# A change to a kernel

A Trainium2 kernel in raw Bass. Each change is traced through the code before it is run; then its result is given, and at the end why.

## The inputs

From the reference program:

~~~python
kernel_name = 'mk_adaln_d2_jaxref_r8_0a8568'
~~~

The reference program's inputs, by name, type and shape:

~~~text
L0_attn_x: float32 [8, 512, 128]
L0_attn_ddlerp_w: float32 [128, 128]
L0_attn_mix_r: float32 [128]
L0_attn_mix_k: float32 [128]
L0_attn_mix_v: float32 [128]
L0_attn_mix_g: float32 [128]
L0_attn_mix_w: float32 [128]
L0_attn_r_w: float32 [128, 128]
L0_attn_k_w: float32 [128, 128]
L0_attn_v_w: float32 [128, 128]
L0_attn_g_w: float32 [128, 128]
L0_attn_w_w: float32 [128, 128]
L0_attn_out_w: float32 [128, 128]
L0_attn_gn_weight: float32 [128]
L0_attn_gn_bias: float32 [128]
L0_ffn_ln_scale: float32 [128]
L0_ffn_ln_bias: float32 [128]
L0_ffn_gate_w: float32 [8, 128]
L0_ffn_Wg: float32 [8, 128, 256]
L0_ffn_Wu: float32 [8, 128, 256]
L0_ffn_Wd: float32 [8, 256, 128]
L0_ffn_sWg: float32 [128, 256]
L0_ffn_sWu: float32 [128, 256]
L0_ffn_sWd: float32 [256, 128]
L0_c: float32 [8, 128]
L0_wmod: float32 [128, 768]
L1_attn_pos_emb: float32 [1024, 128]
L1_attn_global_memory: float32 [1, 64, 128]
L1_attn_conv_w: float32 [128, 128, 4]
L1_attn_conv_b: float32 [128]
L1_attn_gate_w: float32 [256, 128]
L1_attn_gate_b: float32 [128]
L1_attn_out_w: float32 [128, 128]
L1_attn_out_b: float32 [128]
L1_ffn_Wgate: float32 [128, 8]
L1_ffn_bgate: float32 [8]
L1_ffn_W1: float32 [8, 128, 256]
L1_ffn_b1: float32 [8, 256]
L1_ffn_W2: float32 [8, 128, 256]
L1_ffn_b2: float32 [8, 256]
L1_ffn_Wg: float32 [8, 256, 256]
L1_ffn_bg: float32 [8, 256]
L1_ffn_Wl: float32 [8, 256, 256]
L1_ffn_bl: float32 [8, 256]
L1_ffn_W3: float32 [8, 256, 128]
L1_ffn_b3: float32 [8, 128]
L1_c: float32 [8, 128]
L1_wmod: float32 [128, 768]
~~~

## The kernel

This version passes the check below. Parts that the changes do not touch are left out, as marked.

~~~python
from contextlib import ExitStack
import concourse.bass as bass
from concourse import mybir
F32 = mybir.dt.float32
I32 = mybir.dt.int32
U32 = mybir.dt.uint32
ALU = mybir.AluOpType
ACT = mybir.ActivationFunctionType
AX = mybir.AxisListType.X
P = 128
NB, T = 8, 512
NT = T // P
H, DH = 16, 8
E, F = 8, 256
FC = F // P
WIN = 64
G = 64
HG = 4
NHG = H // HG
QD = HG * DH
CAP = NB * T + P
MAXB = 2 * NB * T // P + E
YPAD = 2 * NB * T
ROW = P + 2
# ... lines 25 to 32 left out
C_ID, C_CEN, C_AVG, C_ONE, C_TRI, C_HEAD, C_IOTA = 0, P, 2 * P, 3 * P, 4 * P, 5 * P, 5 * P + H
# ... lines 34 to 36 left out
NC = C_BLK + MAXB
W_DD, W_R, W_K, W_V, W_G, W_W, W_O = range(7)
M_GA, M_SB, M_CB, M_GB = range(4)
def build(nc, io):
    nc.disable_value_cache = True
    with ExitStack() as ctx:
        def sb(name, shape, dt=F32):
            return ctx.enter_context(nc.sbuf_tensor(name, shape, dt))
        def sem(name):
            return ctx.enter_context(nc.semaphore(name))
        psum = ctx.enter_context(nc.psum_tensor("bank", [P, 8, 512], F32))
        bank = [psum[:, i, :] for i in range(8)]
        consts = sb("consts", [P, NC])
        ident, center, avg = consts[:, C_ID:C_ID + P], consts[:, C_CEN:C_CEN + P], consts[:, C_AVG:C_AVG + P]
# ... lines 51 to 80 left out
        gtT = sb("gtT", [P, 2 * G])
        x = sb("x", [P, NT, P])
        X = x[:, :, :]
# ... lines 84 to 95 left out
        expT_l = [e.rearrange("p g n -> p (g n)").rearrange("p (t h k q) -> p t h k q", t=2, k=2, q=WIN) for e in expT]
        w0d_rows = w0d[:, :, :, :].rearrange("p a c n -> p (a c n)").rearrange("p (a n) -> p a n", n=T)
        lgT = [rows[:, 3:5, :], w0d_rows[:, 0:2, :]]
        oT = w0d_rows[:, 2, :]
        xhf = w0d_rows[:, 3, :].rearrange("p (t d) -> p t d", t=NT)
        h2T1 = rows[:, 8, :]
        xTs = [hT[:, 1:T + 1], wsh[:, :]]
# ... lines 103 to 106 left out
        gmk = [rows[:, 9 + i, :].rearrange("p (r k) -> p r k", r=HG) for i in range(2)]
        negmax = rows[:, 11, :]
        maxg = rows[:, 5, :].rearrange("p (t c) -> p t c", t=NT)
# ... lines 110 to 113 left out
        mods = region[0:NB, 8:12, :].rearrange("b (l x) n -> b l x n", l=2)[:, :, 0, :].rearrange("b l (k d) -> b l k d", k=4)
# ... lines 115 to 141 left out
        srt, ex = sb("srt", [P, NT, E]), sb("ex", [P, NT, E])
# ... lines 143 to 159 left out
        nrm = hh[:, 1, :].rearrange("p (l w t h c) -> p l w t h c", l=2, w=2, t=2, c=DH)
        maxl = sb("maxl", [P, NT, P])
        values_g = sb("values_g", [P, NHG, HG * (QD + DH)])
        ones_g = sb("ones_g", [P, HG * (QD + DH)])
        values_l = sb("values_l", [P, NT, H // 2, 2 * DH + 1])
        mask4, mask32 = sb("mask4", [P, HG]), sb("mask32", [P, QD])
        negmask, anymask = sb("negmask", [P, HG]), sb("anymask", [P, 1])
        pick_g, pick_l = sb("pick_g", [P, HG, P]), sb("pick_l", [P, WIN])
# ... lines 168 to 182 left out
        class Semaphores(dict):
            def __missing__(self, name):
                assert name in names, name
                self[name] = sem(name)
# ... lines 187 to 193 stand in the diff
            shape = list(ap.shape)
            shape[axis] = n
            return ap.to_broadcast(shape)
        loads = [(consts[:, :], io["consts"]), (vecs[:, :], io["vecs"]), (cT[:, :, :], io["cT"]),
# ... lines 198 to 207 left out
        xsrc, xres = rows_of(io["x"]), rows_of(io["xres"])
# ... lines 209 to 212 left out
        xout = io["out"].rearrange("b (t p) d -> b p t d", p=P)
        SCAT = 2 * NT * 16
        TAB_STEPS, Q_STEPS, MOD_STEPS = 17, 12, 6
# ... lines 216 to 222 stand in the diff
            return b * PV_STEPS + HG * (r // 2 + 1) if r < HG else b * PV_STEPS + 2 * HG + 2
# ... lines 224 to 235 stand in the diff
                body(i * 2 + (l * PASSES + 1), i, 1, False)
            body((l + 1) * PASSES - 1, PASSES // 2, 0, True)
        def experts_from(engine, l, g, h, halves):
            n = (g - l * PASSES) * 2 * HB + h * HB
            ap = tab[0:1, 1, n:n + halves * HB] if isinstance(n, int) else tab[0:1, 1, bass.ds(n, halves * HB)]
            ex = nc.values_load_multi_w_load_instructions(ap, engines=[engine], min_val=0, max_val=E - 1,
# ... lines 242 to 258 left out
        def settled(eng):
            eng.sem_inc(S["settled"], 1)
# ... lines 261 to 266 left out
        def _(sp):
# ... lines 268 to 308 left out
            def one(ap, b):
                return ap[b:b + 1] if isinstance(b, int) else ap[bass.ds(b, 1)]
            def load_a(b):
                sp.dma_start(xa, one(xsrc, b).squeeze(0)).then_inc(S["load_a"], 16)
            def front(b, p):
                pass
            def step(i, p, units, prev, nxt, prev2):
# ... lines 316 to 341 left out
            def load_front(b):
                sp.dma_start(xf, one(xres, b).squeeze(0)).then_inc(S["load_f"], 16)
                sp.dma_start(yin, one(yres, b).squeeze(0)).then_inc(S["load_f"], 16)
                sp.dma_start(mgb, one(io["mods"][0, :, M_GB * P:(M_GB + 1) * P], b).squeeze(0).partition_broadcast(P)).then_inc(S["load_f"], 16)
            def store_front(b):
                sp.wait_ge(S["c_x0"], b * 3 + 3)
                settled(sp)
# ... lines 349 to 374 stand in the diff
                       (gball, io["mods"][1, :, M_GB * P:(M_GB + 1) * P].partition_broadcast(P))]
                      + [(xall[:, b, :, :], xres[b]) for b in range(NB)])
# ... lines 377 to 383 left out
        Xf = X.rearrange("p t d -> p (t d)")
        @block.vector
        def _(v):
# ... lines 387 to 395 left out
            def router(layer, b, eps, half):
# ... lines 397 to 422 left out
                V.tensor_tensor(ex[:, :, :], srt[:, :, :], bc(srt[:, :, 0], E, 2), ALU.subtract).then_inc(S["r_sorted"], 1)
# ... lines 424 to 437 left out
            def place(layer, b):
                s = S["q_f"]
                n = [0]
                def link(ins):
# ... lines 442 to 449 stand in the diff
                for t in range(NT):
                    link(V.tensor_tensor(base[:, t + 1, :], base[:, t, :], totals[:, t, :], ALU.add))
                link(V.tensor_tensor(pos[:, :, :], ranks, base[:, 0:NT, :], ALU.add))
# ... lines 453 to 462 left out
            def tables(layer):
# ... lines 464 to 470 left out
                nbf, cum, one = tnb[:, 0, :], tnb[:, 1, :], tnb[:, 2, :]
# ... lines 472 to 490 left out
            def experts(l):
                def m(x):
                    return S["m_" + x]
                def first(h):
# ... lines 495 to 516 left out
                def last(h):
# ... lines 518 to 620 left out
            def gate(b, p):
                v.wait_ge(S["a_tg"], b + 1)
                V.scalar_tensor_tensor(out=gss[p], in0=tg, scalar=1.0, in1=bank[2][:, :], op0=ALU.add,
                                       op1=ALU.mult).then_inc(S["a_gs"], 1)
# ... lines 625 to 679 left out
            def front(b, p):
                stats_first(b)
                shift(b)
                lerp(b)
                lerp_rv(b, p)
                gate(b, p)
            def step(i, p, units, prev, nxt, prev2):
# ... lines 687 to 732 left out
            def add_front(b, p):
                v.wait_ge(S["load_f"], 48 * b + 48)
                add_experts(b, "c_x0", xf, mgb)
            def stats_front(b, p):
                ln_stats(xf, "ln1_st", b + NB, statsf, mvf)
            def positions(b, p):
                v.wait_ge(S["c_hT"], b + 1)
                V.tensor_tensor(xTs[p], xTs[p], posT[:, :], ALU.add).then_inc(S["c_xT"], 1)
            def global_keys(b, p):
                v.wait_ge(S["c_comp"], b + 1)
# ... lines 743 to 756 stand in the diff
                    v.wait_ge(S[f"c_pv{r % 2}"], pv_count(b, r))
                V.reciprocal(recg, bank[7]).then_inc(S["c_rec"], 1)
                v.wait_ge(S["c_rec"], b * REC_STEPS + 1)
# ... lines 760 to 766 stand in the diff
                v.wait_ge(S["c_rec"], b * REC_STEPS + l + 2)
                for a in range(2):
                    half = slice(a * WIN, (a + 1) * WIN)
                    V.tensor_tensor(nrm[half, l, :, :, :, :].rearrange("p w t h c -> p w (t h) c"), pv[half, :, :, a * DH:(a + 1) * DH],
                                    bc(recl[half, :, :], DH, 3), ALU.mult).then_inc(S["c_nl"], 1)
            def mix(b, p):
                v.wait_ge(S["c_tm"], b + 1)
# ... lines 774 to 777 left out
                V.scalar_tensor_tensor(out=oT, in0=eT, scalar=0.5, in1=lgT[p][:, 0, :], op0=ALU.mult,
                                       op1=ALU.add).then_inc(S["c_oT"], 1)
# ... lines 780 to 786 stand in the diff
                v.wait_ge(S["c_xh2"], 4 * b + 4)
                v.wait_ge(S["pay_free"], NB + b + 1)
# ... lines 789 to 835 stand in the diff
            V.memset(ones_g[:, :].rearrange("p (r x) -> p r x", x=QD + DH)[:, :, 0:DH], 1.0).then_inc(S["prep_v"], 1)
            v.wait_ge(S["prep_v"], MASKS - 5)
            V.tensor_copy(pick_g[:, :, :], bc(mask32[:, 0:HG], P, 2)).then_inc(S["prep_v"], 1)
            V.tensor_scalar(negmask[:, :], mask32[:, 0:HG], -1.0, None, ALU.mult).then_inc(S["prep_v"], 1)
            V.tensor_reduce(anymask[:, :], mask32[:, 0:HG], axis=AX, op=ALU.max).then_inc(S["prep_v"], 1)
# ... lines 841 to 847 stand in the diff
            for b in range(NB):
                v.wait_ge(S[f"load_y{b // 2}"], 32)
                add_experts(b, "f_x", xall[:, b, :, :], gball[:, b, :], yall[:, b, :, :, :])
        @block.gpsimd
        def _(p):
# ... lines 853 to 866 left out
            def scatter(l, b, k):
                if k == 0:
                    p.wait_ge(S["a_h2" if l == 0 else "c_h2"], 2 * b + 2)
                    p.wait_ge(S["q_f"], (b + l * NB) * Q_STEPS + Q_STEPS)
                else:
                    p.wait_ge(S["copied"], b + l * NB + 1)
                settled(p)
                for t in range(NT):
                    p.indirect_dma_start(io["slots"], bass.IndirectOffsetOnAxis(ap=slot[:, k, t:t + 1], axis=0),
                                         pay[:, k, t, :], None).then_inc(S["scattered"], 16)
            def scattered(l, b):
                p.wait_ge(S["scattered"], (b + l * NB) * SCAT + SCAT)
                p.sem_inc(S["pay_free"], 1)
# ... lines 880 to 903 left out
            def front(b, p_):
                norm_first(b)
                decay(b, p_)
            def step(i, p_, units, prev, nxt, prev2):
# ... lines 908 to 934 left out
            def norm_front(b, q):
                ln_scale("ln1_st", "ln1_rs", b + NB, vepsf, mvf, rstdf)
                normalise("c_xh1", b, xhf, xf, mvf, rstdf)
            def local_keys(b, q):
                p.wait_ge(S["c_xT"], b + 1)
                G_.tensor_tensor(xmk[q][:, 0, :], xTs[q], mask4[:, 0:1].to_broadcast([P, T]), ALU.mult).then_inc(S["c_xm"], 1)
                for r in range(1, HG):
                    G_.tensor_scalar(xmk[q][:, r, :], xTs[q], mask4[:, r:r + 1], None, ALU.mult).then_inc(S["c_xm"], 1)
            def gated_out(b):
                p.wait_ge(S["load_k"], 32 * b + 32)
                G_.tensor_tensor(owg[:, :], wo1[:, :], mrow[:, M_GA, :], ALU.mult).then_inc(S["c_owg"], 1)
                G_.tensor_tensor(obg[:, :], outb[:, :], mrow[0:1, M_GA, :], ALU.mult).then_inc(S["c_owg"], 1)
            def difference(b, q):
# ... lines 948 to 970 stand in the diff
        @block.scalar
        def _(a):
            A = nc.scalar
            a.wait_ge(S["load_w"], 16 * len(loads))
            for l in range(2):
                A.activation(siluc[:, l, :], cT[:, l, :], ACT.Silu).then_inc(S["silu_c"], 1)
# ... lines 977 to 980 left out
            def col(l, k, b):
                return modT[:, l, k, b:b + 1] if isinstance(b, int) else modT[:, l, k, bass.ds(b, 1)]
# ... lines 983 to 1011 left out
            def front(b, p):
                modulate_first(b)
                decide(b)
                key(b, p)
                decay(b, p)
                gate_tanh(b)
            def step(i, p, units, prev, nxt, prev2):
# ... lines 1019 to 1051 left out
            def experts(l):
# ... lines 1053 to 1062 left out
                def gate(h, k):
                    if l == 0:
                        a.wait_ge(m("up"), num(h, k) + 1)
                        A.activation(bG[:, k, :], bank[k][:, 0:F], ACT.Silu).then_inc(m("g"), 1)
                    else:
                        a.wait_ge(m("s2"), num(h, k) - L1 + 1)
                        A.activation(bG[:, k, :], bS[:, k, 0:F], ACT.Silu).then_inc(m("g"), 1)
                def weigh(h, k):
# ... lines 1071 to 1074 left out
                    src = bank[7][:, k * P:(k + 1) * P] if l == 0 else bYb[:, k, :]
# ... lines 1076 to 1139 left out
                    z_T((0, 1))
                passes(a, l, body)
# ... lines 1142 to 1148 stand in the diff
            def local_values(b):
                a.wait_ge(S["c_va_t"], 2 * b + 1)
                for k in range(2):
                    A.activation(values_l[:, :, :, k * DH:(k + 1) * DH],
                                 bank[6].rearrange("p (t k h c) -> p k t h c", t=NT, k=2, c=DH)[:, k, :, :, :], ACT.Copy).then_inc(S["c_va"], 1)
# ... lines 1154 to 1160 stand in the diff
            def less_max_local(b):
                a.wait_ge(S["c_max_t"], 2 * b + 2)
                for r in range(HG):
                    A.activation(negmax_l[:, r, :], bank[4], ACT.Copy, scale=negmask[:, r:r + 1]).then_inc(S["c_neg"], 1)
            def exps(b, k, first):
                a.wait_ge(S["c_E"], b * E_STEPS + (NHG * (k + 1) if k < HG else NHG * HG + 2 * NHG * (k - HG + 1)))
                if k >= 2:
                    a.wait_ge(S[f"c_pv{k % 2}"], pv_count(b, k - 2))
                elif not first:
                    a.wait_ge(S[f"c_pv{k}"], pv_count(b - 1, HG + k))
                for g in range(NHG):
                    if k < HG:
                        A.activation(expT[k % 2][:, g, :], bank[g], ACT.Exp, scale=SCALE).then_inc(S["c_exp"], 1)
                    else:
                        A.activation(expT_l[k % 2][:, :, g % 2 * HG:(g % 2 + 1) * HG, g // 2, :],
# ... lines 1176 to 1221 stand in the diff
        @block.tensor
        def _(t_):
            M = nc.tensor.matmul
            def tile(i):
                return slice(i * P, (i + 1) * P)
            def transposes(out_bank, src):
                for t in range(NT):
                    ins = nc.tensor.transpose(out_bank[:, tile(t)], src[:, t, :], ident)
                return ins
            def project(out, src, layer):
                for t in range(NT):
                    ins = M(out[:, tile(t)], src[:, tile(t)], owg[:, :], start=True, stop=layer == 0)
                    if layer == 1:
                        ins = M(out[:, tile(t)], ones1[:, :], obg[:, :], start=False, stop=True)
                return ins
            def logits(layer, h2T=h2T):
                for t in range(NT):
                    ins = M(bank[ROUTE_BANK[layer]][:, t * E:(t + 1) * E], h2T[:, tile(t)], gatec[:, layer, :], start=True, stop=True)
                return ins
# ... lines 1241 to 1248 stand in the diff
            M(bank[7][:, 0:E], avg, gatetmp[:, :], start=True, stop=True)
            M(bank[7][:, E:2 * E], lnb_bc, gate0[:, :], start=True, stop=True)
# ... lines 1251 to 1255 left out
            for l in range(2):
                M(bank[l][0:NB, 0:3 * P], siluc[:, l, :], wmod[:, l, 2 * P:5 * P], start=True, stop=True)
                M(bank[l][0:NB, 3 * P:4 * P], siluc[:, l, :], wmod[:, l, 5 * P:6 * P], start=True, stop=True).then_inc(S["mod_mm"], 1)
# ... lines 1259 to 1274 left out
            def gate(b):
                mixed(b, bank[2], W_G, 1, "a_g")
# ... lines 1277 to 1293 left out
            def front(b, p):
                first_T(b)
                decide(b)
                key(b)
                decay(b)
                gate(b)
# ... lines 1300 to 1302 left out
            def step(i, p, units, prev, nxt, prev2):
# ... lines 1304 to 1462 left out
                    z_turn((0, 1))
                passes(t_, l, body)
# ... lines 1465 to 1509 stand in the diff
            def max_T(b, src, out, count):
                t_.wait_ge(S["c_mx"], b * UNITS + count)
# ... lines 1512 to 1530 stand in the diff
                    for t in range(2):
                        for w in range(2):
                            toks = slice((2 * l + t) * P + w * WIN, (2 * l + t) * P + (w + 1) * WIN)
                            for g in range(NHG):
                                out = bank[g][w * WIN:(w + 1) * WIN, t * 2 * P:(t + 1) * 2 * P]
                                if bias:
                                    ins = M(out, pick_l[heads(g), :], negmax_l[heads(g), :, toks], start=False, stop=True, skip_group_check=True)
# ... lines 1538 to 1543 stand in the diff
                    t_.wait_ge(S["c_exp"], b * UNITS + r * NHG + g + 1)
                    M(bank[6][heads(g), :], values_g[:, g, r * QD:(r + 1) * QD], expT[r % 2][:, g, :], start=r == 0, stop=r == HG - 1)
# ... lines 1546 to 1654 stand in the diff
def kernel(**inputs):
    import numpy as np
# ... lines 1657 to 1660 left out
    ins = {}
# ... lines 1662 to 1702 left out
    io = {n: nc.dram_tensor("in_" + n, a.shape, F32, kind="ExternalInput").ap() for n, a in ins.items()}
    io["out"] = nc.dram_tensor("out_x", (NB, T, P), F32, kind="ExternalOutput").ap()
    io["xres"] = nc.dram_tensor("xres", (NB, T, P), F32, kind="Internal").ap()
    io["mods"] = nc.dram_tensor("mods", (2, NB, 4 * P), F32, kind="Internal").ap()
    io["slots"] = nc.dram_tensor("slots", (E * CAP + E * P, ROW), F32, kind="Internal").ap()
    io["y"] = nc.dram_tensor("y", (YPAD + 2 * E * P, P), F32, kind="Internal").ap()
# ... lines 1709 to 1711 left out
~~~

## The check

Each version is built for the chip and then run in the instruction-level simulator with its race detector on. The run must end, and the outputs must be finite and agree with the reference within bounds. A version can fail by a data race, a semaphore race, a deadlock, NaN or inf, wrong values, a read of memory that it has not written, or a refusal by the build. The simulator fills memory that was never written with NaN and refuses most reads of bytes that still belong to an earlier tile.

## Change 1, to the kernel above

~~~diff
--- before.py
+++ after.py
@@ -187,7 +187,7 @@
                 return self[name]
         S = Semaphores()
         R_STEPS = (19, 18)
-        ROUTE_BANK = (6, 1)
+        ROUTE_BANK, RANK_BANK = (6, 6), (6, 7)
         block = ctx.enter_context(nc.Block())
         def bc(ap, n, axis):
             ap = ap.unsqueeze(axis)
@@ -216,7 +216,9 @@
         SCALE = float(DH) ** -0.5
         SG, SL = NT * NHG, 2 * NHG
         UNITS = SG + SL
-        RING = (2, 3, 4, 5, 0, 1)
+        BANK_G = (4, 5, 4, 5, 4, 5, 4, 5, 5, 4, 5, 4, 4, 5, 4, 5)
+        BANK_L = (4, 5, 4, 5, 4, 5, 5, 4)
+        VALUES_BANK = (6, 0)
         S_STEPS, E_STEPS, PV_STEPS, REC_STEPS, NEG_STEPS, VA_STEPS = 16, 32, 10, 3, 5, 3
         MASKS = 38
         def pv_count(b, r):
@@ -224,12 +226,9 @@
         def heads(g):
             return slice(g * QD, (g + 1) * QD)
         def attention_rows(eng, front, step):
-            front(0, 0)
-            step(0, 0, True, False, True)
-            for b in range(1, NB - 1):
-                step(b, b % 2, True, True, True)
-            step(NB - 1, 1, True, True, False)
-            step(NB, 0, False, True, False)
+            front()
+            for i in range(NB + 2):
+                step(i, i % 2, i < NB, 1 <= i <= NB, i + 1 < NB, i >= 2)
         def passes(eng, l, body):
             with eng.Fori(0, PASSES // 2) as i:
                 body(i * 2 + l * PASSES, i, 0, False)
@@ -349,26 +348,23 @@
                 sp.dma_start(one(xres, b).squeeze(0), xf).then_inc(S["st_xf"], 16)
                 sp.wait_ge(S["st_xf"], b * 16 + 16)
                 settled(sp)
-            def front(b, p):
-                load_front(b)
-                store_front(b)
-            def step(i, p, units, prev, nxt):
+            def front():
+                load_front(0)
+                store_front(0)
+            def step(i, p, units, prev, nxt, prev2):
                 if nxt:
                     sp.wait_ge(S["c_xh1"], i * NT + NT)
-                    settled(sp)
                     load_front(i + 1)
                 if prev:
-                    sp.dma_start(X, one(xres, i - 1).squeeze(0)).then_inc(S["load_k"], 16)
+                    sp.dma_start(X, xres[i - 1]).then_inc(S["load_k"], 16)
                     sp.dma_start(mrow[:, :, :].rearrange("p k d -> p (k d)"),
-                                 one(io["mods"][1, :, :], i - 1).squeeze(0).partition_broadcast(P)).then_inc(S["load_k"], 16)
+                                 io["mods"][1, i - 1, :].partition_broadcast(P)).then_inc(S["load_k"], 16)
                 if nxt:
                     store_front(i + 1)
                 if prev:
                     sp.wait_ge(S["c_h2"], (i - 1) * 2 + 2)
-                    settled(sp)
-                    sp.dma_start(one(xres, i - 1).squeeze(0), X).then_inc(S["st_x1"], 16)
+                    sp.dma_start(xres[i - 1], X).then_inc(S["st_x1"], 16)
                     sp.wait_ge(S["st_x1"], (i - 1) * 16 + 16)
-                    settled(sp)
             attention_rows(sp, front, step)
             sp.wait_ge(S["q_f"], 2 * NB * Q_STEPS)
             blocks(1, "load_bias", [(bgl[:, :, :], io["bgl"].partition_broadcast(P)), (b3, io["b3"].partition_broadcast(P)),
@@ -442,8 +438,8 @@
                     n[0] += 1
                     ins.then_inc(s, 1)
                     v.wait_ge(s, (b + layer * NB) * Q_STEPS + n[0])
-                ranks = bank[ROUTE_BANK[layer]][:, 64:64 + NT * E].rearrange("p (t e) -> p t e", e=E)
-                totals = bank[ROUTE_BANK[layer]][:, 128:128 + NT * E].rearrange("p (t e) -> p t e", e=E)
+                ranks = bank[RANK_BANK[layer]][:, 64:64 + NT * E].rearrange("p (t e) -> p t e", e=E)
+                totals = bank[RANK_BANK[layer]][:, 128:128 + NT * E].rearrange("p (t e) -> p t e", e=E)
                 link(V.tensor_copy(pay[:, :, :, P + 1].bitcast(U32), dcur[:, :, :]))
                 link(V.tensor_scalar(dcur[:, :, :], dcur[:, :, :], 2.0 * T, None, ALU.add))
                 v.wait_ge(S["q_p"], b + layer * NB + 1)
@@ -743,14 +739,14 @@
                 V.tensor_tensor(gmk[p], bc(gtT[:, :], HG, 1), bc(mask4[:, :], 2 * G, 2), ALU.mult).then_inc(S["c_gm"], 1)
             def max_global(b, n):
                 t, g = n // NHG, n % NHG
-                v.wait_ge(S[f"c_S{t % 2}"], b * S_STEPS + NHG * (t // 2 + 1))
-                V.tensor_reduce(maxg[:, t, g * QD:g * QD + HG], bank[RING[n % 6]].rearrange("p (h k) -> p h k", h=HG),
+                v.wait_ge(S[f"c_S{n % 2}"], b * S_STEPS + n // 2 + 1)
+                V.tensor_reduce(maxg[:, t, g * QD:g * QD + HG], bank[BANK_G[n]].rearrange("p (h k) -> p h k", h=HG),
                                 axis=AX, op=ALU.max).then_inc(S["c_mx"], 1)
             def max_local(b, m):
                 l, g = m // NHG, m % NHG
                 v.wait_ge(S[f"c_S{m % 2}"], b * S_STEPS + 2 * NHG + 2 * (m // 2 + 1))
                 V.tensor_reduce(maxl[:, 2 * l:2 * l + 2, g * QD:g * QD + HG],
-                                bank[4 + m % 2].rearrange("p (t h k) -> p t h k", t=2, h=HG),
+                                bank[BANK_L[m]].rearrange("p (t h k) -> p t h k", t=2, h=HG),
                                 axis=AX, op=ALU.max).then_inc(S["c_mx"], 1)
             def norm_global(b, p):
                 for r in (HG - 2, HG - 1):
@@ -760,7 +756,7 @@
                 V.tensor_tensor(lgT[p][:, 0, :], bank[6], recg, ALU.mult).then_inc(S["c_ng"], 1)
             def norm_local(b, l, first):
                 v.wait_ge(S[f"c_pv{l}"], pv_count(b, HG + l))
-                pv = psum[:, 4 + 2 * l:6 + 2 * l, 0:H * (2 * DH + 1)].rearrange("p w (h c) -> p w h c", c=2 * DH + 1)
+                pv = psum[:, VALUES_BANK[l]:VALUES_BANK[l] + 2, 0:H * (2 * DH + 1)].rearrange("p w (h c) -> p w h c", c=2 * DH + 1)
                 if l or not first:
                     v.wait_ge(S["c_ntr"], b * 2 + l)
                 V.reciprocal(recl[:, :, :], pv[:, :, :, 2 * DH]).then_inc(S["c_rec"], 1)
@@ -780,7 +776,7 @@
             def residual(b, p):
                 v.wait_ge(S["load_k"], 32 * b + 32)
                 v.wait_ge(S["c_proj"], b + 1)
-                V.tensor_tensor(Xf, Xf, bank[6], ALU.add).then_inc(S["c_x"], 1)
+                V.tensor_tensor(Xf, Xf, bank[5], ALU.add).then_inc(S["c_x"], 1)
                 v.wait_ge(S["c_x"], b + 1)
                 ln_stats(X, "ln2_st", b + NB)
             def modulate(b, p):
@@ -789,47 +785,59 @@
                 V.tensor_tensor(h2, xh[:, :, :], bc(mrow[:, M_CB, :], NT, 1), ALU.mult).then_inc(S["c_h2"], 1)
                 v.wait_ge(S["c_h2"], 2 * b + 1)
                 V.tensor_tensor(h2, h2, bc(mrow[:, M_SB, :], NT, 1), ALU.add).then_inc(S["c_h2"], 1)
-            def front(b, p):
-                add_front(b, p)
-                stats_front(b, p)
-                positions(b, p)
-                global_keys(b, p)
-            def step(i, p, units, prev, nxt):
+            def front():
+                add_front(0, 0)
+                stats_front(0, 0)
+                positions(0, 0)
+                global_keys(0, 0)
+            def step(i, p, units, prev, nxt, prev2):
                 b, q = i - 1, 1 - p
-                if prev:
-                    norm_local(b, 1, False)
-                if units:
-                    for n in range(SG):
-                        max_global(i, n)
+                if nxt:
+                    add_front(i + 1, q)
+                    stats_front(i + 1, q)
+                if units:
+                    max_local(i, 0)
+                    max_local(i, 1)
+                if prev2:
+                    router(1, i - 2, 0.0, 1)
+                    place(1, i - 2)
+                if units:
+                    max_local(i, 2)
+                    max_local(i, 3)
                 if prev:
                     mix(b, q)
                 if units:
-                    max_local(i, 0)
-                    max_local(i, 1)
+                    max_local(i, 4)
+                    max_local(i, 5)
+                if nxt:
+                    positions(i + 1, q)
+                if units:
+                    max_local(i, 6)
                 if prev:
                     residual(b, q)
                 if units:
-                    max_local(i, 2)
-                    max_local(i, 3)
-                if nxt:
-                    add_front(i + 1, q)
-                    stats_front(i + 1, q)
-                if units:
-                    for m in range(4, SL):
-                        max_local(i, m)
+                    max_local(i, 7)
+                if nxt:
+                    global_keys(i + 1, q)
+                if units:
+                    norm_global(i, p)
+                if nxt:
+                    for n in range(8):
+                        max_global(i + 1, n)
                 if prev:
                     modulate(b, q)
-                if units:
-                    norm_global(i, p)
-                if nxt:
-                    positions(i + 1, q)
-                    global_keys(i + 1, q)
+                if nxt:
+                    max_global(i + 1, 8)
+                    max_global(i + 1, 9)
                 if units:
                     norm_local(i, 0, not prev)
+                if nxt:
+                    for n in range(10, SG):
+                        max_global(i + 1, n)
+                if units:
+                    norm_local(i, 1, False)
                 if prev:
                     router(1, b, 0.0, 0)
-                    router(1, b, 0.0, 1)
-                    place(1, b)
             V.memset(maxg, 0.0).then_inc(S["prep_v"], 1)
             V.tensor_reduce(mask4[:, :], headmask.rearrange("p (g r) -> p r g", r=HG), axis=AX, op=ALU.max).then_inc(S["prep_v"], 1)
             V.tensor_reduce(mask32[:, :], ident.rearrange("p (g x) -> p x g", x=QD), axis=AX, op=ALU.max).then_inc(S["prep_v"], 1)
@@ -841,7 +849,10 @@
             v.wait_ge(S["prep_v"], MASKS - 1)
             V.tensor_copy(pick_l[:, :], anymask[:, 0:1].to_broadcast([P, WIN])).then_inc(S["prep_v"], 1)
             v.wait_ge(S["prep_v"], MASKS)
-            attention_rows(v, front, step)
+            front()
+            for n in range(SG):
+                max_global(0, n)
+            attention_rows(v, lambda: None, step)
             tables(1)
             experts(1)
             v.wait_ge(S["load_x"], 16 * (1 + NB))
@@ -948,23 +959,26 @@
                 p.wait_ge(S["c_nev"], b * 4 + 4)
                 p.wait_ge(S["c_ng"], b + 1)
                 G_.tensor_tensor(dT, lgT[q][:, 1, :], lgT[q][:, 0, :], ALU.subtract).then_inc(S["c_dl"], 1)
-            def front(b, q):
-                norm_front(b, q)
-                local_keys(b, q)
-            def step(i, q, units, prev, nxt):
+            def front():
+                norm_front(0, 0)
+                local_keys(0, 0)
+            def step(i, q, units, prev, nxt, prev2):
                 b, q_ = i - 1, 1 - q
+                if nxt:
+                    norm_front(i + 1, q_)
                 if prev:
                     gated_out(b)
                     difference(b, q_)
+                if prev2:
+                    scatter(1, i - 2, 0)
+                    scatter(1, i - 2, 1)
+                if prev:
                     ln_scale("ln2_st", "ln2_rs", b + NB)
                     normalise("c_xh2", b)
-                if nxt:
-                    norm_front(i + 1, q_)
+                if prev2:
+                    scattered(1, i - 2)
+                if nxt:
                     local_keys(i + 1, q_)
-                if prev:
-                    scatter(1, b, 0)
-                    scatter(1, b, 1)
-                    scattered(1, b)
             p.wait_ge(S["prep_v"], MASKS)
             attention_rows(p, front, step)
             results(1)
@@ -1142,7 +1156,7 @@
             experts(0)
             def modulate_front(b, p):
                 a.wait_ge(S["c_tr"], b + 1)
-                A.activation(xTs[p], bank[5], ACT.Identity, scale=col(1, 1, b), bias=col(1, 0, b)).then_inc(S["c_hT"], 1)
+                A.activation(xTs[p], bank[4], ACT.Identity, scale=col(1, 1, b), bias=col(1, 0, b)).then_inc(S["c_hT"], 1)
             def compressed(b):
                 a.wait_ge(S["c_conv"], b + 1)
                 A.activation(gtT[:, 0:G], bank[5][:, 0:G], ACT.Identity, bias=vec(V_CONVB)).then_inc(S["c_comp"], 1)
@@ -1154,7 +1168,7 @@
             def global_values(b):
                 a.wait_ge(S["c_va_t"], 2 * b + 2)
                 A.activation(values_g[:, :, :].rearrange("p g (r x) -> p g r x", x=QD + DH)[:, :, :, 0:DH],
-                             bank[7][:, 0:P].rearrange("p (g r c) -> p g r c", g=NHG, c=DH), ACT.Copy).then_inc(S["c_va"], 1)
+                             bank[4][:, 0:P].rearrange("p (g r c) -> p g r c", g=NHG, c=DH), ACT.Copy).then_inc(S["c_va"], 1)
             def less_max_global(b):
                 a.wait_ge(S["c_max_t"], 2 * b + 1)
                 A.activation(negmax, bank[7], ACT.Copy, scale=-1.0).then_inc(S["c_neg"], 1)
@@ -1176,46 +1190,50 @@
                                      bank[g].rearrange("p (t r q) -> p t r q", t=2, r=HG), ACT.Exp, scale=SCALE).then_inc(S["c_exp"], 1)
             def mixed_T(b, p, l):
                 a.wait_ge(S["c_ntr"], b * 2 + l + 1)
-                src = bank[0][0:WIN, :].rearrange("p (w t k q) -> p k w t q", w=2, t=2, k=2)
+                src = bank[5][0:WIN, :].rearrange("p (w t k q) -> p k w t q", w=2, t=2, k=2)
                 for k in range(2):
                     dst = lgT[p][k * WIN:(k + 1) * WIN, 1, :].rearrange("p (l t w q) -> p l w t q", l=2, t=2, w=2)
                     A.activation(dst[:, l, :, :, :], src[:, k, :, :, :], ACT.Copy).then_inc(S["c_nev"], 1)
             def gate_tanh(b):
                 a.wait_ge(S["c_gate"], b + 1)
                 A.activation(tT, bank[6], ACT.Tanh, scale=0.5, bias=gnv[:, 2:3]).then_inc(S["c_tm"], 1)
-            def front(b, p):
-                modulate_front(b, p)
-                compressed(b)
-            def step(i, p, units, prev, nxt):
+            def front():
+                modulate_front(0, 0)
+                compressed(0)
+            def step(i, p, units, prev, nxt, prev2):
                 b, q = i - 1, 1 - p
-                if prev:
-                    mixed_T(b, q, 0)
-                    mixed_T(b, q, 1)
-                if units:
+                if units:
+                    less_max_global(i)
                     local_values(i)
                     global_values(i)
                 if prev:
+                    mixed_T(b, q, 1)
+                if units:
+                    exps(i, 0, not prev)
+                if prev:
                     gate_tanh(b)
-                if units:
-                    less_max_global(i)
-                    for k in range(HG):
-                        exps(i, k, not prev)
+                if prev2:
+                    a.wait_ge(S["r_sorted"], i - 2 + NB + 1)
+                    A.activation(ex[:, :, :], ex[:, :, :], ACT.Exp).then_inc(S["r_exp"], 1)
+                if units:
+                    exps(i, 1, not prev)
+                    exps(i, 2, not prev)
+                if nxt:
+                    modulate_front(i + 1, q)
+                if units:
+                    exps(i, 3, not prev)
+                if nxt:
+                    compressed(i + 1)
+                if units:
                     less_max_local(i)
-                if nxt:
-                    modulate_front(i + 1, q)
-                if units:
                     exps(i, HG, not prev)
+                    exps(i, HG + 1, not prev)
                 if prev:
                     second_copy(1, b)
                     a.wait_ge(S["c_h2p"], b + 1)
                     A.activation(h2T1, bank[4], ACT.Copy).then_inc(S["c_h2T"], 1)
-                if nxt:
-                    compressed(i + 1)
-                if units:
-                    exps(i, HG + 1, not prev)
-                if prev:
-                    a.wait_ge(S["r_sorted"], b + NB + 1)
-                    A.activation(ex[:, :, :], ex[:, :, :], ACT.Exp).then_inc(S["r_exp"], 1)
+                if units:
+                    mixed_T(i, p, 0)
             a.wait_ge(S["prep_v"], MASKS)
             attention_rows(a, front, step)
             experts(1)
@@ -1241,8 +1259,8 @@
             def rank(l, b):
                 t_.wait_ge(S["q_m"], b + l * NB + 1)
                 ms = msum[:, :, :].rearrange("p t e -> p (t e)")
-                M(bank[ROUTE_BANK[l]][:, 64:64 + NT * E], consts[:, C_TRI:C_TRI + P], ms, start=True, stop=True)
-                M(bank[ROUTE_BANK[l]][:, 128:128 + NT * E], consts[:, C_ONE:C_ONE + P], ms, start=True, stop=True).then_inc(S["q_p"], 1)
+                M(bank[RANK_BANK[l]][:, 64:64 + NT * E], consts[:, C_TRI:C_TRI + P], ms, start=True, stop=True)
+                M(bank[RANK_BANK[l]][:, 128:128 + NT * E], consts[:, C_ONE:C_ONE + P], ms, start=True, stop=True).then_inc(S["q_p"], 1)
             t_.wait_ge(S["load_w"], 16 * len(loads))
             t_.wait_ge(S["prep_v"], 30)
             t_.wait_ge(S["silu_c"], 2)
@@ -1465,45 +1483,51 @@
             experts(0)
             def front_T(b):
                 t_.wait_ge(S["c_xh1"], 4 * b + 4)
-                transposes(bank[5], xhf).then_inc(S["c_tr"], 1)
+                transposes(bank[4], xhf).then_inc(S["c_tr"], 1)
             def compress(b, p):
                 t_.wait_ge(S["c_xT"], b + 1)
                 for k in range(4):
                     ins = M(bank[5][:, 0:G], convw[:, k, :], xTs[p][:, k:4 * G:4], start=k == 0, stop=k == 3)
                 ins.then_inc(S["c_conv"], 1)
-            def local_values(b, p, first):
-                if not first:
-                    t_.wait_ge(S["c_nl"], b * 4)
+            def local_values(b, p):
                 for t in range(NT):
                     ins = nc.tensor.transpose(bank[6][:, tile(t)], xTs[p][:, tile(t)], ident)
                 ins.then_inc(S["c_va_t"], 1)
             def global_values(b):
-                nc.tensor.transpose(bank[7][:, 0:P], gtT[:, :], ident).then_inc(S["c_va_t"], 1)
-            def score_global(b, p, n, first):
+                nc.tensor.transpose(bank[4][:, 0:P], gtT[:, :], ident).then_inc(S["c_va_t"], 1)
+            def score_global(b, p, n, prev):
                 t, g = n // NHG, n % NHG
                 if n == 0:
                     t_.wait_ge(S["c_gm"], b + 1)
-                if n >= 6:
-                    t_.wait_ge(S["c_mx"], b * UNITS + n - 5)
-                elif not first:
-                    if n < 2:
-                        t_.wait_ge(S["c_exp"], b * UNITS - 1 + n)
-                    elif n < 4:
-                        t_.wait_ge(S["c_nl"], b * 4 - 2)
-                    elif n == 4:
-                        t_.wait_ge(S["c_nev"], b * 4)
-                    else:
-                        t_.wait_ge(S["q_f"], (b + (NB - 1)) * Q_STEPS)
-                M(bank[RING[n % 6]], xTs[p][heads(g), tile(t)], gmk[p][heads(g), :, :], start=True, stop=True).then_inc(S[f"c_S{t % 2}"], 1)
-            def score_local(b, p, m):
+                    if b:
+                        t_.wait_ge(S["c_neg"], (b - 1) * NEG_STEPS + NEG_STEPS)
+                elif n == 1:
+                    t_.wait_ge(S["c_comp"], b + 1)
+                elif n == 9 and prev:
+                    t_.wait_ge(S["c_h2T"], b - 1)
+                elif n == 13 and b:
+                    t_.wait_ge(S["c_nev"], (b - 1) * 4 + 2)
+                else:
+                    last = max(w for w in range(n) if BANK_G[w] == BANK_G[n])
+                    t_.wait_ge(S["c_mx"], b * UNITS + last + 1)
+                M(bank[BANK_G[n]], xTs[p][heads(g), tile(t)], gmk[p][heads(g), :, :], start=True, stop=True).then_inc(S[f"c_S{n % 2}"], 1)
+            def score_local(b, p, m, nxt):
                 l, g = m // NHG, m % NHG
                 if m == 0:
                     t_.wait_ge(S["c_xm"], b * HG + HG)
-                t_.wait_ge(S["c_mx"], b * UNITS + SG - 1 + m)
+                    t_.wait_ge(S["c_va"], b * VA_STEPS + VA_STEPS)
+                elif m == 1:
+                    if b:
+                        t_.wait_ge(S["c_nev"], b * 4)
+                elif m == 7 and nxt:
+                    t_.wait_ge(S["c_hT"], b + 2)
+                else:
+                    last = max(w for w in range(m) if BANK_L[w] == BANK_L[m])
+                    t_.wait_ge(S["c_mx"], b * UNITS + SG + last + 1)
                 for t in range(2):
                     for w in range(2):
                         toks = slice((2 * l + t) * P + w * WIN, (2 * l + t) * P + (w + 1) * WIN)
-                        ins = M(bank[4 + m % 2][w * WIN:(w + 1) * WIN, t * 2 * P:(t + 1) * 2 * P], xTs[p][heads(g), toks],
+                        ins = M(bank[BANK_L[m]][w * WIN:(w + 1) * WIN, t * 2 * P:(t + 1) * 2 * P], xTs[p][heads(g), toks],
                                 xmk[p][heads(g), :, toks], start=True, stop=True)
                         if t:
                             ins.then_inc(S[f"c_S{m % 2}"], 1)
@@ -1512,19 +1536,19 @@
                 for t in range(NT):
                     ins = nc.tensor.transpose(out[:, tile(t)], src[:, t, :], ident)
                 ins.then_inc(S["c_max_t"], 1)
-            def again_global(b, p, r):
+            def again_global(b, p, r, bias):
                 for g in range(NHG):
-                    if r == 0:
-                        t_.wait_ge(S["c_mx"], b * UNITS + 11 + g)
-                    else:
+                    if bias:
+                        M(bank[g], pick_g[heads(g), r, :], negmax[heads(g), :], start=False, stop=True).then_inc(S["c_E"], 1)
+                        continue
+                    if r:
                         t_.wait_ge(S["c_exp"], b * UNITS + (r - 1) * NHG + g + 1)
+                    elif b and g < 2:
+                        t_.wait_ge(S["c_nl"], b * 4)
+                    elif b:
+                        t_.wait_ge(S["c_exp"], b * UNITS)
                     M(bank[g], gmk[p][heads(g), r, :], xTs[p][heads(g), :], start=True, stop=False)
-                if r == 0:
-                    t_.wait_ge(S["c_neg"], b * NEG_STEPS + 1)
-                for g in range(NHG):
-                    M(bank[g], pick_g[heads(g), r, :], negmax[heads(g), :], start=False, stop=True).then_inc(S["c_E"], 1)
             def again_local(b, p, l):
-                t_.wait_ge(S["c_exp"], b * UNITS + (HG + l) * NHG)
                 for bias in range(2):
                     if bias and l == 0:
                         t_.wait_ge(S["c_neg"], b * NEG_STEPS + NEG_STEPS)
@@ -1538,6 +1562,8 @@
                                     if t:
                                         ins.then_inc(S["c_E"], 1)
                                 else:
+                                    if t == 0 and w == 0:
+                                        t_.wait_ge(S["c_exp"], b * UNITS + (HG + l - 1) * NHG + g + 1)
                                     M(out, xTs[p][heads(g), toks], xmk[p][heads(g), :, toks], start=t == 0, stop=False, skip_group_check=True)
             def attend_global(b, r):
                 for g in range(NHG):
@@ -1546,109 +1572,145 @@
                 for g in range(NHG):
                     M(bank[7][heads(g), :], ones_g[:, r * QD:(r + 1) * QD], expT[r % 2][:, g, :], start=r == 0,
                       stop=r == HG - 1).then_inc(S[f"c_pv{r % 2}"], 1)
-            def attend_local(b, l):
-                t_.wait_ge(S["c_exp"], b * UNITS + (HG + l) * NHG + NHG)
-                for t in range(2):
-                    for h in range(H // 2):
-                        o = (t * (H // 2) + h) * (2 * DH + 1)
-                        for w in range(2):
-                            ins = M(bank[4 + 2 * l + w][:, o:o + 2 * DH + 1], expT_l[l][w * WIN:(w + 1) * WIN, t, h, :, :].rearrange("p k q -> p (k q)"),
-                                    values_l[w * WIN:(w + 1) * WIN, 2 * l + t, h, :], start=True, stop=True)
-                            if t and h == H // 2 - 1:
-                                ins.then_inc(S[f"c_pv{l}"], 1)
+            def attend_local(b, l, t):
+                if t == 0:
+                    t_.wait_ge(S["c_exp"], b * UNITS + (HG + l) * NHG + NHG)
+                for h in range(H // 2):
+                    o = (t * (H // 2) + h) * (2 * DH + 1)
+                    for w in range(2):
+                        ins = M(bank[VALUES_BANK[l] + w][:, o:o + 2 * DH + 1], expT_l[l][w * WIN:(w + 1) * WIN, t, h, :, :].rearrange("p k q -> p (k q)"),
+                                values_l[w * WIN:(w + 1) * WIN, 2 * l + t, h, :], start=True, stop=True)
+                        if t and h == H // 2 - 1:
+                            ins.then_inc(S[f"c_pv{l}"], 1)
             def turn_out(b, l):
                 t_.wait_ge(S["c_nl"], b * 4 + 2 * l + 2)
-                if l:
-                    t_.wait_ge(S["c_nev"], b * 4 + 2)
                 for w in range(2):
                     for t in range(2):
-                        ins = M(bank[0][0:WIN, tile(w * 2 + t)], nrm[:, l, w, t, :, :].rearrange("p h c -> p (h c)"), ident, start=True, stop=True)
+                        ins = M(bank[5][0:WIN, tile(w * 2 + t)], nrm[:, l, w, t, :, :].rearrange("p h c -> p (h c)"), ident, start=True, stop=True)
                 ins.then_inc(S["c_ntr"], 1)
             def gate(b, q):
                 t_.wait_ge(S["c_nev"], b * 4 + 4)
                 t_.wait_ge(S["c_ng"], b + 1)
                 M(bank[6], gwT[:, 0, :], lgT[q][:, 1, :], start=True, stop=False)
                 M(bank[6], gwT[:, 1, :], lgT[q][:, 0, :], start=False, stop=True).then_inc(S["c_gate"], 1)
-            def front(b, p):
-                front_T(b)
-                compress(b, p)
-            def step(i, p, units, prev, nxt):
+            def front():
+                front_T(0)
+                compress(0, 0)
+                for n in range(SG):
+                    score_global(0, 0, n, False)
+            def step(i, p, units, prev, nxt, prev2):
                 b, q = i - 1, 1 - p
                 if units:
-                    for n in range(4):
-                        score_global(i, p, n, not prev)
+                    t_.wait_ge(S["c_mx"], i * UNITS + SG)
+                    max_T(i, maxg, bank[7], SG)
+                    again_global(i, p, 0, False)
                 if prev:
                     turn_out(b, 1)
                 if units:
-                    local_values(i, p, not prev)
+                    if prev2:
+                        t_.wait_ge(S["r_sorted"], i - 2 + NB + 1)
+                    local_values(i, p)
                     global_values(i)
-                    for n in range(4, 8):
-                        score_global(i, p, n, not prev)
+                    t_.wait_ge(S["c_neg"], i * NEG_STEPS + 1)
+                    again_global(i, p, 0, True)
+                    score_local(i, p, 0, nxt)
+                    score_local(i, p, 1, nxt)
+                if prev2:
+                    rank(1, i - 2)
+                if prev:
+                    gate(b, q)
+                if units:
+                    again_global(i, p, 1, False)
+                    again_global(i, p, 1, True)
+                    score_local(i, p, 2, nxt)
+                    score_local(i, p, 3, nxt)
+                    if prev:
+                        t_.wait_ge(S["c_tm"], b + 1)
+                    if prev2:
+                        t_.wait_ge(S["q_f"], (i - 2 + NB) * Q_STEPS + Q_STEPS)
+                    attend_global(i, 0)
+                    again_global(i, p, 2, False)
+                    again_global(i, p, 2, True)
+                    score_local(i, p, 4, nxt)
+                    score_local(i, p, 5, nxt)
+                if nxt:
+                    t_.wait_ge(S["c_mx"], i * UNITS + SG + 5)
+                    front_T(i + 1)
+                if units:
+                    attend_global(i, 1)
+                    again_global(i, p, 3, False)
+                    again_global(i, p, 3, True)
+                    score_local(i, p, 6, nxt)
+                    score_local(i, p, 7, nxt)
                 if prev:
                     if units:
-                        t_.wait_ge(S["c_va"], i * VA_STEPS + 2)
-                    gate(b, q)
-                if units:
-                    for n in range(8, SG):
-                        score_global(i, p, n, not prev)
-                    t_.wait_ge(S["c_va"], i * VA_STEPS + VA_STEPS)
-                    max_T(i, maxg, bank[7], SG)
-                    again_global(i, p, 0)
-                    score_local(i, p, 0)
-                    score_local(i, p, 1)
-                if prev:
+                        t_.wait_ge(S["c_mx"], i * UNITS + SG + 7)
                     t_.wait_ge(S["c_owg"], 2 * b + 2)
                     t_.wait_ge(S["c_oT"], b + 1)
-                    project(bank[6], oT, 1).then_inc(S["c_proj"], 1)
-                if units:
-                    again_global(i, p, 1)
-                    score_local(i, p, 2)
-                    score_local(i, p, 3)
+                    project(bank[5], oT, 1).then_inc(S["c_proj"], 1)
+                if units:
+                    attend_global(i, 2)
+                    max_T(i, maxl, bank[4], UNITS)
+                if nxt:
                     if prev:
                         t_.wait_ge(S["c_x"], b + 1)
-                    else:
-                        t_.wait_ge(S["c_va"], i * VA_STEPS + 2)
-                    attend_global(i, 0)
-                    again_global(i, p, 2)
-                    score_local(i, p, 4)
-                    score_local(i, p, 5)
-                    attend_global(i, 1)
-                    again_global(i, p, 3)
-                    score_local(i, p, 6)
-                    score_local(i, p, 7)
-                    attend_global(i, 2)
-                    max_T(i, maxl, bank[4], UNITS)
+                    compress(i + 1, q)
+                if units:
                     attend_global(i, 3)
-                if nxt:
-                    front_T(i + 1)
-                if units:
                     again_local(i, p, 0)
+                if nxt:
+                    score_global(i + 1, q, 0, prev)
+                    score_global(i + 1, q, 1, prev)
+                if units:
+                    again_local(i, p, 1)
+                if nxt:
+                    score_global(i + 1, q, 2, prev)
+                    score_global(i + 1, q, 3, prev)
+                if units:
+                    t_.wait_ge(S["c_ng"], i + 1)
+                    attend_local(i, 0, 0)
+                if nxt:
+                    score_global(i + 1, q, 4, prev)
+                    score_global(i + 1, q, 5, prev)
+                if units:
+                    attend_local(i, 0, 1)
+                if nxt:
+                    score_global(i + 1, q, 6, prev)
+                    score_global(i + 1, q, 7, prev)
                 if prev:
-                    if units:
+                    if nxt:
+                        t_.wait_ge(S["c_mx"], (i + 1) * UNITS + 7)
+                    elif units:
                         t_.wait_ge(S["c_neg"], i * NEG_STEPS + NEG_STEPS)
                     t_.wait_ge(S["c_h2"], 2 * b + 2)
                     transposes(bank[4], h2).then_inc(S["c_h2p"], 1)
-                if units:
-                    again_local(i, p, 1)
-                if nxt:
-                    compress(i + 1, q)
-                if units:
-                    if prev:
-                        t_.wait_ge(S["c_h2T"], b + 1)
-                    if nxt:
-                        t_.wait_ge(S["c_comp"], i + 2)
-                    attend_local(i, 0)
+                if nxt:
+                    score_global(i + 1, q, 8, prev)
+                if units:
+                    attend_local(i, 1, 0)
+                if nxt:
+                    score_global(i + 1, q, 9, prev)
+                    score_global(i + 1, q, 10, prev)
+                if units:
+                    attend_local(i, 1, 1)
+                if nxt:
+                    score_global(i + 1, q, 11, prev)
+                    t_.wait_ge(S["c_mx"], (i + 1) * UNITS + 11)
+                if units:
+                    turn_out(i, 0)
+                if nxt:
+                    score_global(i + 1, q, 12, prev)
                 if prev:
+                    if units:
+                        t_.wait_ge(S["c_nl"], i * 4 + 2)
+                    else:
+                        t_.wait_ge(S["c_tm"], b + 1)
                     t_.wait_ge(S["c_h2T"], b + 1)
-                    if units:
-                        t_.wait_ge(S["c_exp"], i * UNITS + (HG + 1) * NHG + 2)
                     logits(1, h2T1).then_inc(S["c_lg"], 1)
-                if units:
-                    t_.wait_ge(S["c_ng"], i + 1)
-                    attend_local(i, 1)
-                    turn_out(i, 0)
-                if prev:
-                    rank(1, b)
+                if nxt:
+                    score_global(i + 1, q, 13, prev)
+                    score_global(i + 1, q, 14, prev)
+                    score_global(i + 1, q, 15, prev)
             t_.wait_ge(S["prep_v"], MASKS)
             attention_rows(t_, front, step)
             experts(1)
~~~

### Trace

1. Hunks in order.
 - Banks: `ROUTE_BANK, RANK_BANK = (6, 6), (6, 7)`; `RING` becomes `BANK_G`, `BANK_L`, `VALUES_BANK`.
 - `attention_rows`: now `front()` and ten unrolled steps with a `prev2` flag.
 - Sync: plain indices; three `settled(sp)` calls removed.
 - Vector: ranks, maxima, local values and the residual move banks; globals of row i+1 move into step i; the router splits over two steps.
 - GpSimd: scatter of row i-2 moves into step i.
 - Scalar: sources become banks 4 and 5; `mixed_T(i, p, 0)` moves to the end of step i.
 - Tensor: rank, front, score, again, attend and turn_out have new banks and waits; the `c_nev` wait in `turn_out` goes.

2. Counts first. UNITS = 24. Each of `c_S0` and `c_S1` gets 8 increments from globals and 4 times 2 from locals, which is S_STEPS = 16. The global wait `b * S_STEPS + n // 2 + 1` fits n = 0 (1), n = 7 (4 on `c_S1`), n = 15 (8). The local wait for m = 7 is 8 + 8 = 16. Locals of row i precede globals of row i+1 on both Vector and Tensor, so no increment of another row can fill a count.

3. Does a global score overwrite an unread bank?
 - Row 0: n = 0 in bank 4 waits `c_gm`, which follows `c_comp`. n = 1 in bank 5 waits `c_comp`.
 - Middle row b = i + 1: n = 0 waits `c_neg` 5b, the last reader of `max_T` in bank 4.
 - The h2 transposes in bank 4 wait `c_mx` (i+1)*24+7, so n = 6 has been read. n = 9 then waits `c_h2T` b-1, which is row b-2, the row transposed.
 - n = 8 in bank 5 waits for n = 7. `turn_out(i, 0)` in bank 5 waits count 11, so n = 10 has been read.
 - n = 13 waits `c_nev` 4(b-1)+2, both copies of `mixed_T(i, p, 0)`. The other n take `last`.
 These orders hold.

4. Local scores. m = 0 in bank 4 waits `c_va` 3b+3, so `global_values` has left it. m = 1 in bank 5 waits `c_nev` 4b; for b = 0 the earlier wait `c_mx` 16 covers n = 15. `front_T(i + 1)` in bank 4 waits SG+5, which covers m = 4; m = 7 waits `c_hT` i+2. `project` in bank 5 waits SG+7, which covers m = 6. For i = 0 there is no project, and `compress(1)` in bank 5 follows `max_T(..., UNITS)`, which waited count 24.

5. Values banks. `attend_local(i, 0, 0)` in 6 and 7 waits `c_ng` i+1. The l = 1 values go to banks 0 and 1 after all 24 `c_exp` of the row. Next row, `again_global` r = 0 waits `c_nl` 4b for g < 2 and `c_exp` 24b for the rest. Logits in bank 6 wait `c_nl` 4i+2, hence after `norm_local(i, 0)`. `local_values` in bank 6 waits `r_sorted`, whose increment follows the logits being used by the sort. Rank in bank 7 follows the wait `c_neg` 5i+1 that ends the `max_T` read; `attend_global(i, 0)` then waits `q_f` for the rank readers. No conflict shows here.

6. Could the split router deadlock? Tensor issues `rank(1, i - 2)`, waiting `q_m`, before `gate(b, q)`. Scalar issues `gate_tanh(b)`, waiting `c_gate`, before the router's Exp. If `q_m` came only after `r_exp`, the queues would close a cycle. The lines that post `q_m` are left out (the router body is mostly unprinted), so this stays open and carries no verdict.

7. Other queues. `modulate(b)` waits `pay_free` NB+b+1; the increment for row b-1 comes from `scattered(1, i - 2)` in the same step, after `normalise`, which needs `residual(b)` only, already ahead of `modulate` on Vector. `place(1, i - 2)` precedes both. On Sync, X and mrow are reloaded after `st_x1` of the previous row, itself behind `c_h2`. No cycle appears in these lines.

8. Now the removed wait. The old `turn_out` held `if l: t_.wait_ge(S["c_nev"], b * 4 + 2)`, since both halves share one bank. The new one has only `t_.wait_ge(S["c_nl"], b * 4 + 2 * l + 2)`, and both halves write `bank[5][0:WIN, tile(w * 2 + t)]`, the same bytes. What now keeps l = 1 off the read by `mixed_T(b, p, 0)`? For rows 0 to 6 it is n = 13 of the next row: step i has `nxt`, and Tensor waits `c_nev` 4i+2 before going on to step i+1.

9. Last row, i = 7: `nxt` is `i + 1 < NB`, which is 8 < 8, false. No `score_global` is issued. Tensor runs `turn_out(7, 0)` after `c_nl` 30, incrementing `c_ntr` to 15. After it come `c_nl` 30, `c_h2T` 7 and the logits of row 6. Step 8 has units false and prev true, so the next instruction group is `turn_out(7, 1)`, waiting only `c_nl` 32.

10. Can `c_nl` 32 imply that Scalar has read? It comes from `norm_local(7, 1, False)`: waits on `c_pv1`, on `c_ntr` 7*2+1 = 15, and on its own `c_rec`. None is posted by Scalar after `mixed_T(7, 1, 0)`, its last work in step 7. `c_pv1` is posted by `attend_local(7, 1, 1)`, ahead of the turn.

11. Can `c_h2T` 7 imply it? Its increment is the Activation into `h2T1` for row 6, which stands before `mixed_T(i, p, 0)` on Scalar. It says nothing about the later read.

12. So after `c_ntr` 15, Scalar reads `src = bank[5][0:WIN, :]` in two Activations, while Vector does a reciprocal and two products and releases Tensor to write the same bank. Nothing orders the Tensor write after the Scalar reads. The Trainium skill's PSUM page says a TensorE write and a ScalarE access to one bank and quadrant must be kept apart by a semaphore, since the hardware does not arbitrate. Scalar may well finish earlier in time, but that is not an order.

13. Weighing. The unordered pair in bank 5 at row 7 is certain in the dependence graph whatever the timing. The router cycle of step 6 hangs on unprinted lines and ranks below it. The forecast is a data race between `turn_out(7, 1)` and `mixed_T(7, 1, 0)`.

Verdict before the run: it fails with a data race (chance of passing: 10 in 100).

### Result

The version failed with a data race.

~~~text
PsumBankConflict: PSUM bank conflict (core 0): PE WRITE(bank) and the earlier Activation READ(bank) both use PSUM bank 5, partitions 0-31, and nothing orders them: the earlier instruction is Activation instruction #745 and engine PE is only synchronized with Activation instructions through #743.
Prior Instruction I-10500 : ACT Activation out=[dt.float32@w0d_set+131584:[[2048, 64], [64, 2], [128, 2], [1, 64]]] in=[dt.float32@bank_set+2624:[[4096, 64], [128, 4], [1, 64]], 0, 1, 0] func=ActivationFunctionType.Copy  update:S[c_nev]++1
Current Instruction I-16978 :  PE Matmult wait:S[c_nl]>=32 out=[dt.float32@bank_set+2560:[[4096, 64], [1, 128]]] in=[dt.float32@consts_set:[[752, 128], [1, 128]], dt.float32@hh_set+768:[[1024, 128], [1, 64]]] start_tensor_calc=True stop_tensor_calc=True tile_size=(128, 64) tile_position=(0, 0) 
~~~

## Trying a fix

Steps 8 to 12 found this fault. I-16978 is the PE Matmult of `turn_out(7, 1)`, waiting only `c_nl` 32; I-10500, Activation #745, is `mixed_T(7, 7 % 2, 0)`'s bank 5 read. PE is synchronized only through #743, so `turn_out` must supply `c_nev` 30.

~~~diff
--- before.py
+++ after.py
@@ -1585,4 +1585,6 @@
             def turn_out(b, l):
                 t_.wait_ge(S["c_nl"], b * 4 + 2 * l + 2)
+                if l:
+                    t_.wait_ge(S["c_nev"], b * 4 + 2)
                 for w in range(2):
                     for t in range(2):
~~~

Each row adds four to `c_nev`, two from each half, so 4b+2 covers both Scalar reads of the first half. Rows 0 to 6 already passed that count at n = 13. At row 7 Scalar needs only `c_ntr` 15, already posted by `turn_out(7, 0)`, so no cycle arises. The remaining risk is a second fault in the drain steps 8 and 9, where gate and rank follow `q_m`, or in the left-out expert waits. Chance of passing: 84 in 100.

The patched version passed the check.

The run confirms that the restored wait cures the race; it was not run on a chip. For rows 0 to 6 `score_global` at n = 13 already waits for the same count, so the line adds order only at row 7 and keeps the rest of the change. There the turn waits for two Scalar copies. A wait just before `turn_out(b, 1)` in `step` would serve as well.

## Why change 1 failed

Two halves that share one bank need an order from the readers of the first half to the write of the second, on every row. Before the change `turn_out` held it itself, by `if l: t_.wait_ge(S["c_nev"], b * 4 + 2)`. By the Trainium skill's PSUM page, hardware does not arbitrate such a TensorE write against a ScalarE read, so a chip could raise the collision or copy wrong data (not run).

The trace in hindsight. The forecast was right, and steps 8 to 12 decided it. Their counts, recounted, agree with the code and the message.

Step 6 rested on the unprinted router body and rightly stayed open. The patched version keeps that order and passed, so the suspected cycle does not close.

Step 7 did not count `pay_free`. At one `scattered` call a row, the calls of both layers through row b-1 give NB+b (those of layer 0 are not printed), while `modulate` waits NB+b+1, so one more increment likely stands in left-out lines.

To carry over. When a reordering drops a wait because a neighbouring instruction's wait covers it, check the first and last trips where that neighbour is not issued, here the last row without `nxt`.
